# Layer-0 early edge octets normalised in pairs, and node-table statistics taken in two batches, with the DVE and ACT start-up order of the fast path rewritten

A Trainium2 kernel in raw Bass, reviewed for correctness before it was run.

## The reference

~~~python
import numpy as np
import jax
import jax.numpy as jnp
def _softmax(x, axis=-1):
    return jax.nn.softmax(x, axis=axis)
def _gelu(x):
    return jax.nn.gelu(x, approximate=True)
def _silu(x):
    return jax.nn.silu(x)
def _sigmoid(x):
    return jax.nn.sigmoid(x)
def _layernorm(x, axis=-1, eps=1e-05):
    m = jnp.mean(x, axis=axis, keepdims=True)
    v = jnp.var(x, axis=axis, keepdims=True)
    return (x - m) / jnp.sqrt(v + eps)
def _scatter_add(tgt, idx, src, axis=0):
    return tgt.at[idx].add(src)
def _segment_sum(src, seg, n):
    return jax.ops.segment_sum(src, seg, n)
kernel_name = 'mk_gnn_preln_d2_gnn_r16_502ddf'
def setup_inputs(seed: int=0):
    np.random.seed(seed)
    _w = jnp.asarray
    def _rec_inputs():
        import jax
        import jax.numpy as jnp
        _gk = jax.random.key(seed)
        x = -0.0003713 + 1 * jax.random.normal(jax.random.fold_in(_gk, 1), (6250, 128), jnp.float32)
        _s = jax.random.randint(jax.random.fold_in(_gk, 2), (50000,), 0, 6250, jnp.int32)
        _d = jax.random.randint(jax.random.fold_in(_gk, 3), (50000,), 0, 6250, jnp.int32)
        _loop = jnp.arange(6250, dtype=jnp.int32)
        src = jnp.concatenate([_s, _d, _loop])
        dst = jnp.concatenate([_d, _s, _loop])
        _o = jnp.argsort(dst, stable=True)
        src = src[_o]
        dst = dst[_o]
        edge_type_4 = jax.random.randint(jax.random.fold_in(_gk, 13), (106250,), 0, 4, jnp.int32)
        edge_weight = jax.random.uniform(jax.random.fold_in(_gk, 14), (106250,), jnp.float32, 0.0, 1)
        return (x, src, dst, edge_type_4, edge_weight)
    x, src, dst, edge_type_4, edge_weight = _rec_inputs()
    def _L0_gnn_setup():
        import jax, jax.numpy as jnp
        import numpy as np
        N_NODES = 6250
        N_EDGES = 100000
        D = 128
        key = jax.random.key(seed)
        k1, k2, k3, k4, k5, k6 = jax.random.split(key, 6)
        x = jax.random.normal(k1, (N_NODES, D), dtype=jnp.float32)
        W = jax.random.normal(k2, (D, D), dtype=jnp.float32) * (1.0 / np.sqrt(D))
        b = jax.random.normal(k3, (D,), dtype=jnp.float32) * 0.01
        edge_weight = jax.random.uniform(k4, (N_EDGES,), dtype=jnp.float32)
        src = jax.random.randint(k5, (N_EDGES,), 0, N_NODES, dtype=jnp.int32)
        dst = jnp.sort(jax.random.randint(k6, (N_EDGES,), 0, N_NODES, dtype=jnp.int32))
        return {'x': x, 'W': W, 'b': b, 'edge_weight': edge_weight, 'src': src, 'dst': dst}
    _L0_gnn_all = _L0_gnn_setup()
    _L0_gnn_in = {k: v for k, v in _L0_gnn_all.items() if k in ('W', 'b')}
    del _L0_gnn_all
    def _L1_gnn_setup():
        import jax, jax.numpy as jnp
        import numpy as np
        N_NODES = 3125
        N_EDGES = 40000
        HIDDEN = 128
        EDGE_TYPES = 4
        key = jax.random.key(seed)
        ks = jax.random.split(key, 12)
        H, T = (HIDDEN, EDGE_TYPES)
        s1 = 1.0 / np.sqrt(2 * H)
        s2 = 1.0 / np.sqrt(H)
        return {'x': jax.random.normal(ks[0], (N_NODES, H), dtype=jnp.float32), 'edge_index': jax.random.randint(ks[1], (2, N_EDGES), 0, N_NODES, dtype=jnp.int64), 'edge_type': jax.random.randint(ks[2], (N_EDGES,), 0, T, dtype=jnp.int64), 'W1': jax.random.uniform(ks[3], (T, 2 * H, H), jnp.float32, -s1, s1), 'b1': jax.random.uniform(ks[4], (T, H), jnp.float32, -s1, s1), 'W2': jax.random.uniform(ks[5], (T, H, H), jnp.float32, -s2, s2), 'b2': jax.random.uniform(ks[6], (T, H), jnp.float32, -s2, s2), 'W_ih': jax.random.uniform(ks[7], (3 * H, H), jnp.float32, -s2, s2), 'W_hh': jax.random.uniform(ks[8], (3 * H, H), jnp.float32, -s2, s2), 'b_ih': jax.random.uniform(ks[9], (3 * H,), jnp.float32, -s2, s2), 'b_hh': jax.random.uniform(ks[10], (3 * H,), jnp.float32, -s2, s2)}
    _L1_gnn_all = _L1_gnn_setup()
    _L1_gnn_in = {k: v for k, v in _L1_gnn_all.items() if k in ('W1', 'b1', 'W2', 'b2', 'W_ih', 'W_hh', 'b_ih', 'b_hh')}
    del _L1_gnn_all
    return {'x': x, 'src': src, 'dst': dst, 'edge_type_4': edge_type_4, 'edge_weight': edge_weight, 'L0_gnn_W': _L0_gnn_in['W'], 'L0_gnn_b': _L0_gnn_in['b'], 'L1_gnn_W1': _L1_gnn_in['W1'], 'L1_gnn_b1': _L1_gnn_in['b1'], 'L1_gnn_W2': _L1_gnn_in['W2'], 'L1_gnn_b2': _L1_gnn_in['b2'], 'L1_gnn_W_ih': _L1_gnn_in['W_ih'], 'L1_gnn_W_hh': _L1_gnn_in['W_hh'], 'L1_gnn_b_ih': _L1_gnn_in['b_ih'], 'L1_gnn_b_hh': _L1_gnn_in['b_hh']}
def reference(x, src, dst, edge_type_4, edge_weight, L0_gnn_W, L0_gnn_b, L1_gnn_W1, L1_gnn_b1, L1_gnn_W2, L1_gnn_b2, L1_gnn_W_ih, L1_gnn_W_hh, L1_gnn_b_ih, L1_gnn_b_hh):
    import jax
    import jax.numpy as jnp
    def _L0_gnn_ref(x, W, b, edge_weight, src, dst):
        import jax, jax.numpy as jnp
        import numpy as np
        N_NODES = 6250
        N_EDGES = 100000
        D = 128
        h = x @ W.T + b
        msgs = h[src] * edge_weight[:, None]
        out = jax.ops.segment_sum(msgs, dst, num_segments=N_NODES)
        return out
    def _L1_gnn_ref(x, edge_index, edge_type, W1, b1, W2, b2, W_ih, W_hh, b_ih, b_hh):
        import jax, jax.numpy as jnp
        import numpy as np
        N_NODES = 3125
        N_EDGES = 40000
        HIDDEN = 128
        EDGE_TYPES = 4
        num_nodes = x.shape[0]
        src, dst = (edge_index[0], edge_index[1])
        msg_input = jnp.concatenate([x[src], x[dst]], axis=1)
        n_types = W1.shape[0]
        msgs = jnp.zeros((msg_input.shape[0], x.shape[1]), dtype=x.dtype)
        for t in range(n_types):
            h = jax.nn.relu(msg_input @ W1[t] + b1[t])
            m = h @ W2[t] + b2[t]
            msgs = msgs + jnp.where((edge_type == t)[:, None], m, jnp.zeros((), x.dtype))
        agg = jax.ops.segment_sum(msgs, dst, num_segments=num_nodes)
        gi = agg @ W_ih.T + b_ih
        gh = x @ W_hh.T + b_hh
        i_r, i_z, i_n = jnp.split(gi, 3, axis=1)
        h_r, h_z, h_n = jnp.split(gh, 3, axis=1)
        r = jax.nn.sigmoid(i_r + h_r)
        z = jax.nn.sigmoid(i_z + h_z)
        n = jnp.tanh(i_n + r * h_n)
        return (1.0 - z) * n + z * x
    edge_index = jnp.stack([src, dst])
    h = jnp.maximum(_layernorm(x, axis=-1), 0.0)
    x = x + _L0_gnn_ref(h, L0_gnn_W, L0_gnn_b, edge_weight, src, dst)
    h = jnp.maximum(_layernorm(x, axis=-1), 0.0)
    x = x + _L1_gnn_ref(h, edge_index, edge_type_4, L1_gnn_W1, L1_gnn_b1, L1_gnn_W2, L1_gnn_b2, L1_gnn_W_ih, L1_gnn_W_hh, L1_gnn_b_ih, L1_gnn_b_hh)
    return x
_drawn_inputs = setup_inputs
def setup_inputs(seed=0):
    import zlib
    import numpy as np
    out = dict(_drawn_inputs(seed))
    spreads = {}
    factors = {'L1_gnn_b1': 7.402, 'L1_gnn_b_ih': 8.0, 'L1_gnn_b_hh': 8.0}
    for name, (base, spread) in spreads.items():
        noise = np.random.default_rng([zlib.crc32(name.encode()), seed]).standard_normal(out[name].shape)
        drawn = base * np.exp(spread * noise) if base else spread * noise
        out[name] = jnp.asarray(drawn.astype(out[name].dtype))
    for name, factor in factors.items():
        out[name] = (out[name] * factor).astype(out[name].dtype)
    return out
~~~

## The kernel before

This version passed the check below.

Parts that the change does not touch are left out, as marked.

~~~python
from contextlib import ExitStack
import math
import numpy as np
import concourse.bass as bass
from concourse import mybir
from concourse.alu_op_type import AluOpType as ALU
F32 = mybir.dt.float32
BF16 = mybir.dt.bfloat16
I32 = mybir.dt.int32
U8 = mybir.dt.uint8
ACT = mybir.ActivationFunctionType
AX = mybir.AxisListType.X
P = 128
WIN = 32
GT = 4
PR = 2
GP = GT // PR
NG = 4
UT = GT * NG
CW = 125
LAG = 3
FAR = 1.0e6
EPS = 1e-5
MAGIC = 12582912.0
def gnn_program(nc, x, src, dst, etype, eweight, W0, b0, W1, b1, W2, b2, Wih, Whh, bih, bhh, out):
    N, D = x.shape
    E = src.shape[0]
    T = W1.shape[0]
    KEYS = WIN * T
    NCH = N // CW
    NTILE = -(-E // P)
    NB = -(-NTILE // UT)
    NT = NB * UT
    NBLK = 4
    PB = NT // PR // NBLK
    NCOL = NT + UT
    NW = -(-N // WIN)
    NPAD = NW * WIN
    LASTB = NPAD - WIN
    PIECES = ((0, 16), (16, 32), (32, NCH))
    NPC = len(PIECES)
    assert NBLK * PB * PR == NT and PB <= P
    TO = NBLK * PR
    OCT = TO * P
    HROWS, SG, DROP = 18, 2, 25
    OW = OCT // SG
    SEG = OW + DROP
    SEG1 = SEG + 1
    ROWE = SG * SEG
    NR = HROWS + -(-(E - HROWS * OCT) // ROWE)
    LASTE = E - HROWS * OCT - (NR - 1 - HROWS) * ROWE
    TAIL = LASTE - SEG
    FT = NR * TO
    EC = HROWS * TO
    NTF = (NR - 1) * TO + (SG - 1) * OW // P + -(-TAIL // P)
    assert SG == 2 and 0 < TAIL <= OW and N * 2048 <= 1 << 24 and DROP < 32
    RATE0, RATE1 = P * N / E, SEG * P / OW * N / E
    BEHIND, SLOPE = 48.0, 1.11
    SHORT = EC * (RATE1 - RATE0)
    SLACK = SLOPE * BEHIND + N * (1.0 - SLOPE)
# ... lines 61 to 66 left out
    h0_tab = nc.dram_tensor("h0_tab", [N, D], F32).ap()
    p_tab = nc.dram_tensor("p_tab", [N, T * D], F32).ap()
    q_tab = nc.dram_tensor("q_tab", [NPAD, T * D], F32).ap()
    h_tab = nc.dram_tensor("h_tab", [NCH * P, CW], F32).ap()
    c_tab = nc.dram_tensor("c_tab", [NCH * T, CW], F32).ap()
    key_tab = nc.dram_tensor("key_tab", [FT * P], BF16).ap()
    base_tab = nc.dram_tensor("base_tab", [NR * (NBLK + 1)], I32).ap()
    a_tab = nc.dram_tensor("a_tab", [NCH * P, CW], F32).ap()
    p_rows = p_tab.rearrange("n (t d) -> (n t) d", t=T)
    q_rows = q_tab.rearrange("n (t d) -> (n t) d", t=T)
    with ExitStack() as ctx:
        def sb(name, shape, dt=F32):
            return ctx.enter_context(nc.sbuf_tensor(name, shape, dt))
        def sem(name):
            return ctx.enter_context(nc.semaphore(name))
        FW = D + 2 * T + 2
# ... lines 83 to 90 left out
        ECOL = NBLK * PR * P
# ... lines 92 to 94 left out
        HT = 3
# ... lines 96 to 134 left out
        G = sb("G", [P, NG, GT, D])
# ... lines 136 to 164 left out
        LIN = NCH * D
        x_rows = accs[0:CW, 0:LIN].rearrange("p (c d) -> p c d", d=D)
        TG = [(c, min(4, NCH - c)) for c in range(0, NCH, 4)]
# ... lines 168 to 174 left out
        HALVES = (slice(0, 112), slice(112, CW))
        cntb = sb("cntb", [T + 1, 2, CW])
        g_cnt = cntb[:, 0, :]
        NGRP = -(-NTF // GT)
        R0, R1 = 6, 12
        HR = 4
        NPAIR = NCH // 2
        NOCT = NR
# ... lines 183 to 186 left out
        next_t = nodehot[0:CW, :, :, :].rearrange("p a b n -> p (a b n)")[:, NOCT:2 * NOCT]
        def slot0(k):
            return accs[:, F0 + k * TO * FW:F0 + (k + 1) * TO * FW].rearrange("p (t f) -> p t f", f=FW)
        def ones_of(k):
            return accs[:, k * TO * CW:(k + 1) * TO * CW].rearrange("p (t n) -> p t n", n=CW)
        AF = Z0 + 16 * D
        RC = SG * SEG1
        K16 = AF + 9 * RC
        X1 = K16 + OCT // 2
        T_PIECES = ((0, 16), (16, 32), (32, 46), (46, NCH))
# ... lines 197 to 202 left out
            return (t if dt == F32 else t.bitcast(dt)).rearrange("p (g e) -> p g e", g=SG)
        dst_r, src_r, typ_r = (row_array(n, I32) for n in range(3))
        w_r, dif_r, loop_r, shift_r, word_r, wl_r = (row_array(n) for n in range(3, 9))
        src_f = row_array(8)
        pack_r = (row_array(0, I32), row_array(2, I32))
        moves_r, word_i, kv_i, tl_i = row_array(1, I32), row_array(6, I32), row_array(5, I32), row_array(4, I32)
        tl_r, key_r = row_array(0), row_array(1)
        hotT_i = hotT[:, :, :].rearrange("p a b -> p (a b)").bitcast(I32)
        word_t = src4_t
        EARLY = 9
        BEFORE = 2
        def gathered0(o, h):
            return 16 * sum(o_ * TO + t < NTF
                            for o_ in range(o % R0, o + 1, R0) for t in range(h * GT, (h + 1) * GT))
        def gathered1(g):
            return 16 * sum(g_ * GT + t < NTF for g_ in range(g % R1, g + 1, R1) for t in range(GT))
        key16 = accs[0:NR, K16:K16 + OCT // 2].bitcast(BF16)
        key_rows = [a[:, :, :, :].rearrange("p a b n -> p (a b n)").bitcast(BF16) for a in (nodew, nodehot)]
        h1_pair = h1b[:, 0:2, :].rearrange("p a n -> p (a n)")
        cnt_pair = cntb[0:T, :, :].rearrange("p a n -> p (a n)")
        free0 = G[:, :, :, :].rearrange("p a t d -> p (a t d)")
        sT = free0[:, 0:2 * CW]
        x_in = [free0[0:CW, (k + 1) * 2 * D:(k + 2) * 2 * D].rearrange("p (c d) -> p c d", c=2) for k in range(2)]
        est = [free0[:, 6 * D + k * TO * 6:6 * D + (k + 1) * TO * 6].rearrange("p (t k) -> p t k", k=6) for k in range(2)]
        e_shift, e_var, e_r, e_root, e_scale = ([free0[:, 7 * D + (2 * i + k) * TO:7 * D + (2 * i + k + 1) * TO]
                                                 for k in range(2)] for i in range(5))
        stats2 = free0[:, 8 * D:8 * D + 12].rearrange("p (c k) -> p c k", k=6)
        rs2 = free0[:, 8 * D + 12:8 * D + 14]
        h_in = [free0[0:CW, 8 * D + 16 + k * 2 * D:8 * D + 16 + (k + 1) * 2 * D].rearrange("p (c d) -> p c d", c=2) for k in range(2)]
        hot_st = hot[0:CW, :, :, :].rearrange("p a b k -> p a (b k)")
        def p_st(c):
            return hot_st[:, 2, :] if c == NCH - 1 else (st[0:CW, 1, :], hot_st[:, 0, :])[c % 2]
        def q_st(c):
            return hot_st[:, 3, :] if c == NCH - 1 else (st[0:CW, 2, :], hot_st[:, 1, :])[c % 2]
        def slot1(k):
            if k < NG:
                return G[:, k]
            if k < 2 * NG:
                return edge0[:, (k - NG) * GT * D:(k - NG + 1) * GT * D].rearrange("p (t d) -> p t d", d=D)
# ... lines 242 to 245 left out
        pb = [ctx.enter_context(nc.psum_tensor(f"bank{i}", [P, 512], F32)) for i in range(8)]
# ... lines 247 to 281 left out
        MD = Steps("mid_d", "x1 stats mean eps inv twice half rstd h q")
        MA = Steps("mid_a", "sums cnt x1 sqrt hT p zero")
        MP = Steps("mid_p", "agg hT p q")
        UD = Steps("upd_d", "rh pre diff zdiff new out")
        UA = Steps("upd_a", "agg r z n")
        UP = Steps("upd_p", "agg gates outT")
        RING = NG
# ... lines 289 to 292 left out
        LR = 96
# ... lines 294 to 311 left out
        ROWS_IN = 5 * 16
# ... lines 313 to 318 left out
        EDGES_IN = 3 * 16
        EDGE_BANK = (6, 4, 6, 4, 6, 4)
        EARLY_BANK = (6, 7, 6)
        iota_p = pb[1][:, 0:P]
        SUM_BANK = (0, 2, 3)
        turn_bank = pb[6]
        PQ_BANK = (5, 7)
        WLOADS = 4 * 16
        W12_IN = 4 * 16
        def sp_edges(eng):
            eng.wait_ge(s["prep"], 2)
            eng.wait_ge(s["preC"], 1)
            eng.wait_ge(s["typ_in"], ROWS_IN)
            load_edges(eng, src, src_i, 1, "g_src_in")
# ... lines 333 to 352 left out
        def sp_table_rows(eng):
            for i, (a, b) in enumerate(T_PIECES):
                for h in HALVES:
                    eng.dma_start(t_rows[i][h], x_lin[h, a:b, :]).then_inc(s_t[i], 16)
        def sp_bases(eng):
            eng.wait_ge(s["prep"], 4)
# ... lines 359 to 372 left out
        def sp_x(eng):
            for h in range(2):
                for o in range(BEFORE):
                    eng.wait_ge(s_g0[o][h], 16 * GT)
            for i, (a, b) in enumerate(PIECES):
                for h in HALVES:
                    eng.dma_start(x_rows[h, a:b, :], x_lin[h, a:b, :]).then_inc(s_x[i], 16)
            eng.wait_ge(s["xs_pad"], 1)
            for a, b in PIECES:
                for h in HALVES:
                    eng.dma_start(xs[h, a:b, 0:D], x_mod[h, a:b, :]).then_inc(s["x_again"], 16)
        def act_prologue(eng):
            eng.dma_start(w_raw[:, 0, :], W0).then_inc(s["w0_in"], 16)
            eng.dma_start(b0bc[:, :], b0.rearrange("(a d) -> a d", a=1).to_broadcast([P, D])).then_inc(s["bias_in"], 16)
            eng.dma_start(b1r[:, :], b1.rearrange("(a t) d -> a (t d)", a=1).to_broadcast([P, T * D])).then_inc(s["bias_in"], 16)
            eng.wait_ge(s["const"], 5)
            def ld(to, ap):
# ... lines 390 to 403 left out
        def act_turned(eng, ks):
            for k in ks:
                n = TG[k][1]
                eng.wait_ge(s["tab_t"], k + 1)
                if k >= 4:
                    eng.wait_ge(s["tab_m"], k - 3)
                eng.activation(hot_rows[:, k % 4, 0:n * CW], pb[k % 2][:, 0:n * CW], ACT.Relu).then_inc(s["tab_c"], 1)
        def act_float(eng, k, a, a_i):
            eng.wait_ge(s[k], EDGES_IN)
# ... lines 413 to 418 left out
        def act_early(eng, n):
            to = (src_t[:, 0:EC], word_t[:, 0:EC], w2_t[:, 0:EC, 0])[n]
            eng.wait_ge(s["preT"], n + 1)
            eng.activation(early_columns(to), pb[EARLY_BANK[n]][:, 0:EC].rearrange("e (k p) -> e k p", k=TO), ACT.Copy).then_inc(s["preC"], 1)
        def act_late(eng):
            for n, (to, r) in enumerate(((word_t[:, EC:FT], HROWS), (w2_t[:, EC:FT, 0], HROWS), (w2_t[:, EC:FT, 1], HROWS),
# ... lines 425 to 431 left out
        def act_keys16(eng):
            eng.wait_ge(s["moved"], 2)
            eng.activation(key16.rearrange("p (g e) -> p g e", g=SG), key_r[:, :, 0:OW], ACT.Copy).then_inc(s["key16_in"], 1)
        def act_root(eng, b, here):
            cols = slice(*here)
            eng.wait_ge(s["stats0"], 3 * b + 1)
            eng.activation(sd0[:, cols], var0[:, cols], ACT.Sqrt).then_inc(s["sqrt0"], 1)
        def act_edges(eng, arrays):
            for n in arrays:
# ... lines 441 to 444 left out
                HK = NBLK * PR // 2
# ... lines 446 to 494 left out
        def pe_early(eng, n):
            a, k, v = ((src_f, "floats", 1), (word_r, "packed", 1), (w_r, "w_in", ROWS_IN))[n]
            eng.wait_ge(s[k], v)
            if n == 2:
                eng.wait_ge(s["preC"], 1)
            for k in range(TO):
                g, c = divmod(k * P, OW)
# ... lines 502 to 524 left out
        def pool_prologue(eng):
# ... lines 526 to 536 left out
            eng.memset(zrows, 0.0).then_inc(s["qpad"], 1)
            eng.memset(w2_t[:, 0:EC, 1], 0.0).then_inc(s["early_set"], 1)
            eng.memset(typ2[:, 0:EC, 1], float(T)).then_inc(s["early_set"], 1)
        def pool_sums(eng):
            eng.memset(xs[:, :, :], 0.0).then_inc(s["xs_pad"], 1)
        in_order = [0]
        def seq(eng, ins):
# ... lines 544 to 633 left out
        def dve_early(eng):
            eng.wait_ge(s["preC"], 2)
            unpack_words(eng, slice(0, EC), hotT_i[:, 1024:1024 + EC], hotT_i[:, 1024 + EC:1024 + 2 * EC])
        def dve_loops(eng):
# ... lines 638 to 640 left out
            seq(eng, eng.tensor_scalar(shift_r[:, :, here], shift_r[:, :, here], 0.0, float(DROP), ALU.max, ALU.min))
            eng.wait_ge(s["preC"], 1)
            eng.tensor_tensor(wl_r[:, :, here], loop_r[:, :, ahead], w_r[:, :, ahead], ALU.mult)
            seq(eng, eng.scalar_tensor_tensor(dif_r[:, :, here], typ_r[:, :, ahead], -float(T), loop_r[:, :, ahead], ALU.add, ALU.mult))
# ... lines 645 to 676 left out
        def dve_edge_pads(eng):
            for k, n in (("src_in", ROWS_IN - 16), ("typ_in", ROWS_IN), ("w_in", ROWS_IN)):
                eng.wait_ge(s[k], n)
            eng.wait_ge(s["preC"], 1)
            eng.memset(src_i[LR:PB, :, :], 0).then_inc(s["g_pads"], 1)
            eng.memset(dst_i[LR:PB, :, :], int(FAR)).then_inc(s["g_pads"], 1)
# ... lines 683 to 715 left out
        def shares(b):
            c0, c1 = PIECES[b]
            n = c1 - c0
            return range(c0, c0 + n * 7 // 16), range(c0 + n * 7 // 16, c0 + n * 11 // 16), range(c0 + n * 11 // 16, c1)
        def dve_stats(eng, here, rows_of, loaded):
            eng.wait_ge(loaded, 32)
            for c in range(*here):
                ins = eng.bn_stats(xstats[:, c, :], rows_of[:, c - here[0], :])
            seq(eng, ins)
        def dve_variance(eng, here):
            cols = slice(*here)
            sh, va, r = shift0[:, cols], var0[:, cols], rs0[:, cols]
# ... lines 728 to 732 left out
            seq(eng, eng.scalar_tensor_tensor(va, va, 1.0 / D, r, ALU.mult, ALU.add))
            eng.tensor_scalar(va, va, EPS, None, ALU.add).then_inc(s["stats0"], 1)
        def dve_scales(eng, b, here):
            cols = slice(*here)
            sh, va, r, q = shift0[:, cols], var0[:, cols], rs0[:, cols], sd0[:, cols]
# ... lines 738 to 741 left out
            seq(eng, eng.reciprocal(r, q))
            eng.scalar_tensor_tensor(sh, sh, -1.0, r, ALU.mult, ALU.mult).then_inc(s["stats0"], 1)
            eng.tensor_scalar(q, r, 2.0, None, ALU.mult).then_inc(s["stats0"], 1)
        def act_normalize(eng, b):
            eng.wait_ge(s["stats0"], 3 * b + 3)
            for c in shares(b)[0]:
                ins = eng.activation(x_rows[:, c, :], x_rows[:, c, :], ACT.Relu, bias=shift0[:, c:c + 1], scale=sd0[:, c:c + 1])
            ins.then_inc(s["norm0_a"], 1)
        def scaled(eng, b, share):
            eng.wait_ge(s["stats0"], 3 * b + 3)
            for c in share:
                ins = eng.tensor_scalar(x_rows[:, c, :], x_rows[:, c, :], sd0[:, c:c + 1], shift0[:, c:c + 1],
# ... lines 754 to 759 left out
        def dve_table(eng, ks):
            eng.wait_ge(s["bias_in"], 32)
            for k in ks:
                n = TG[k][1]
# ... lines 764 to 804 left out
        X_AGAIN = 2 * NPC * 16
# ... lines 806 to 846 left out
        def l0_pool(eng):
# ... lines 848 to 856 left out
            def step(j, n, q, w, left):
# ... lines 858 to 860 left out
                for t in range(GT):
                    k = g.slot * GT + t
                    eng.indirect_dma_start(G[:, g.slot, t, :], None, h0_tab,
                                           bass.IndirectOffsetOnAxis(rowno[:, 0, k:k + 1], 0)).then_inc(s_g0[g.slot + BEFORE][0], 16)
            layer(eng, step, lambda c, pairs, k: None, sweep_end=sweep_end)
        def l0_dve(eng):
# ... lines 867 to 872 left out
            eng.wait_ge(s["zero"], 1)
            def hots(g):
                cols = bass.ds(g.col, GT)
                eng.wait_ge(*grp("out0", g, NG))
                eng.tensor_tensor(typew[:, g.slot, :, 0:T], mid(iota[:, 0:T], GT), bcast(typ_g[:, cols], T), ALU.is_equal)
                eng.tensor_copy(typew[:, g.slot, :, T:T + 1], w_g[:, cols].unsqueeze(2))
                eng.tensor_tensor(nodehot[:, g.slot], mid(iota[:, 0:WIN], GT), bcast(rel_g[:, cols], WIN),
                                  ALU.is_equal).then_inc(s["dv0"], 1)
                eng.wait_ge(s["dv0"], g.gi + 1)
                eng.tensor_tensor(nodew[:, g.slot], nodehot[:, g.slot], bcast(w_g[:, cols], WIN),
                                  ALU.mult).then_inc(s["hot0"], 1)
            AHEAD = 2
# ... lines 885 to 949 left out
        def l0_pe(eng):
# ... lines 951 to 955 left out
            def step(j, n, q, w, left):
                g = Group(j, n, q)
                eng.wait_ge(*grp("hot0", g))
                eng.wait_ge(s_g0[g.slot + BEFORE][0], g.gathered)
                pairs_in(eng, "acc0", g, back=1)
                o = pb[g.two]
# ... lines 962 to 1007 left out
        ALL_STORED = 16 + 16 * NCH
        def l1_pool(eng):
# ... lines 1010 to 1017 left out
            R = NW * NB * NG
# ... lines 1019 to 1029 left out
        def l1_sp(eng):
# ... lines 1031 to 1040 left out
            AHEAD = NG // 2
# ... lines 1042 to 1052 left out
            layer(eng, step, chunk, sweep_start)
            eng.wait_ge(s["upd_st"], 16 * NCH + 16)
        def l1_dve(eng):
            eng.sem_inc(s["hot1"], RING)
# ... lines 1057 to 1062 left out
            eng.wait_ge(s["zeroed"], 1)
            MA.wait(eng, "zero", NCH - 1)
            def hots(g):
                eng.wait_ge(*grp("out1", g, NG))
                eng.tensor_tensor(hot[:, g.slot], mid(iota[:, :], GT), bcast(key_t[:, bass.ds(g.col, GT)], KEYS),
# ... lines 1068 to 1114 left out
        def l1_act(eng):
# ... lines 1116 to 1123 left out
            def relu(g):
                eng.wait_ge(*grp("sum1", g))
                eng.activation(rows[:, g.two], rows[:, g.two], ACT.Relu).then_inc(s["relu1"], 1)
            def step(j, n, q, w, left):
                if 1 < left:
# ... lines 1129 to 1151 left out
        def l1_pe(eng):
# ... lines 1153 to 1155 left out
            R = NW * NT // PR
            sums_in(eng, "acc0", R)
            MD.wait(eng, "q", NCH - 1)
            MA.wait(eng, "p", NCH - 1)
            def turn(g):
                eng.wait_ge(*grp("hot1", g))
# ... lines 1162 to 1234 left out
        U_AGG, U_AGGC, U_GATE, U_RZ, U_PRE, U_TANH, U_NEW, U_OUT, U_ADD, U_ST = 1, 2, 3, 3, 4, 4, 5, 6, 7, 8
        SEEN0, WEIGHED0 = 3, 1
        UNITS = [range(0, 1)] + [range(2 * p - 1, 2 * p + 1) for p in range(1, NPAIR)] + [range(NCH - 1, NCH)]
        NUNIT = len(UNITS)
        LASTU = NUNIT - 1
        NSPREAD = LASTU - 2
# ... lines 1241 to 1244 left out
        STAGES = "tr sT w0 x1 hT h1 p pe q qe lt lc lw la".split()
        WIDE = (0, 1, 2, 3, 4, 5, 6, 7, 7, 8, 8, 9, 9, 10)
        NEARER = {0: (0, 0, 1, 1, 2, 2, 2, 3, 3, 4, 4, 5, 6, 7), 1: (0, 1, 1, 2, 2, 3, 3, 4, 4, 5, 5, 6, 6, 7),
                  2: (0, 1, 1, 2, 3, 3, 4, 5, 5, 6, 6, 7, 7, 8), 3: (0, 1, 1, 2, 3, 3, 4, 5, 5, 6, 6, 7, 7, 8),
                  4: (0, 1, 2, 2, 3, 4, 5, 6, 6, 7, 7, 8, 8, 9)}
        SPREAD = [{n: starts(u) + d for n, d in zip(STAGES, NEARER.get(NSPREAD - 1 - u, WIDE))} for u in range(NSPREAD)]
        assert all(b["p"] >= a["lc"] for a, b in zip(SPREAD, SPREAD[1:]))
        STEP_OF = {LASTU - 2: tuple(summed(LASTU - 2) + i for i in range(4)), LASTU - 1: (NOCT - 2, NOCT - 1),
# ... lines 1253 to 1260 left out
        LATE_AT = 13
        MOVES_AT = (2, 4, 6, 8, 10)
# ... lines 1263 to 1266 left out
        def octet_rows(eng, o, table):
            for t in range(TO):
# ... lines 1269 to 1271 left out
                eng.indirect_dma_start(slot0(o % R0)[:, t, 0:D], None, table,
                                       bass.IndirectOffsetOnAxis(src_t[:, k:k + 1], 0)).then_inc(s_g0[o % R0][t // GT], 16)
        def pool_first_octets(eng):
            eng.wait_ge(s["preC"], 1)
            for o in range(BEFORE):
                octet_rows(eng, o, x)
        def f0_pool(eng):
            for o in range(BEFORE, NOCT):
                if o >= R0:
                    eng.wait_ge(s["out0"], o - R0 + 1)
                if o == EARLY:
                    eng.wait_ge(s["tab"], 32 * len(T_PIECES))
                if o == HROWS:
                    eng.wait_ge(s["unpacked"], 1)
                octet_rows(eng, o, x if o < EARLY else h0_tab)
        def f0_dve(eng):
            eng.wait_ge(s["preC"], 3)
            eng.wait_ge(s["early_set"], 2)
            eng.wait_ge(s["xs_pad"], 1)
            eng.tensor_copy(iota_p, iota[:, :]).then_inc(s["iota_set"], 1)
            eng.wait_ge(s["iota_set"], 1)
            eng.wait_ge(s["bias_in"], 32)
            var2, sq2, r2 = mv2[0:CW, :, 1], sd2[0:CW, :], rs2[0:CW, :]
            def hots(o):
                cols, G0 = slice(o * TO, (o + 1) * TO), slot0(o % R0)
                if o >= HR:
                    eng.wait_ge(s["out0"], o - HR + 1)
                eng.tensor_copy(G0[:, :, D + 2 * T:FW], w2_t[:, cols, :])
                eng.tensor_tensor(G0[:, :, D:D + 2 * T].rearrange("p t (h k) -> p t h k", h=2),
                                  iota_p[:, 0:T].unsqueeze(1).unsqueeze(1).to_broadcast([P, TO, 2, T]),
                                  typ2[:, cols, :].unsqueeze(3).to_broadcast([P, TO, 2, T]), ALU.is_equal)
                eng.tensor_tensor(ones_of(o % HR), mid(iota_p[:, 0:CW], TO), bcast(rel_t[:, cols], CW),
                                  ALU.is_equal).then_inc(s["hot0"], 1)
            def edge_stats(o):
                b = o % 2
                sh, va, r = e_shift[b], e_var[b], e_r[b]
                for h in range(2):
                    eng.wait_ge(s_g0[o % R0][h], gathered0(o, h))
                if o >= 2:
                    eng.wait_ge(s["dv0"], 2 * o - 2)
                for t in range(TO):
                    ins = eng.bn_stats(est[b][:, t, :], slot0(o % R0)[:, t, 0:D])
                seq(eng, ins)
                mean_e, m2_e, mean_o, m2_o = (est[b][:, :, i] for i in (1, 2, 4, 5))
                eng.tensor_tensor(sh, mean_e, mean_o, ALU.add)
                eng.scalar_tensor_tensor(va, m2_e, EPS * D, m2_o, ALU.add, ALU.add)
                seq(eng, eng.tensor_tensor(r, mean_e, mean_o, ALU.subtract))
                seq(eng, eng.scalar_tensor_tensor(r, r, 0.25, r, ALU.mult, ALU.mult))
                eng.scalar_tensor_tensor(va, va, 1.0 / D, r, ALU.mult, ALU.add).then_inc(s["e_var"], 1)
            def edge_scales(o):
                b = o % 2
                sh, va, r, q, sc = e_shift[b], e_var[b], e_r[b], e_root[b], e_scale[b]
                eng.wait_ge(s["e_root"], o + 1)
                seq(eng, eng.tensor_tensor(r, q, q, ALU.mult))
                seq(eng, eng.tensor_tensor(r, r, va, ALU.add))
                seq(eng, eng.reciprocal(r, r))
                seq(eng, eng.tensor_tensor(r, r, q, ALU.mult))
                seq(eng, eng.scalar_tensor_tensor(sc, r, 2.0, w2_t[:, o * TO:(o + 1) * TO, 0], ALU.mult, ALU.mult))
                eng.scalar_tensor_tensor(sh, sh, -0.5, sc, ALU.mult, ALU.mult).then_inc(s["e_scale"], 1)
            def loop_rows(p):
                eng.wait_ge(s["acc0"], summed(p))
                eng.wait_ge(s_hl[p % 2], 16 * (p // 2 + 1))
                c0, c1 = UNITS[p][0], chunks_to(p)
                for k, c in enumerate(UNITS[p]):
                    eng.scalar_tensor_tensor(xs[0:CW, c, 0:D], h_in[p % 2][:, k, :], xs[0:CW, c, FW - 1:FW], xs[0:CW, c, 0:D],
                                             ALU.mult, ALU.add)
                eng.tensor_tensor(xs[0:CW, c0:c1, D:D + T], xs[0:CW, c0:c1, D:D + T], xs[0:CW, c0:c1, D + T:D + 2 * T], ALU.add)
                eng.tensor_tensor(xs[0:CW, c0:c1, FW - 2:FW - 1], xs[0:CW, c0:c1, FW - 2:FW - 1], xs[0:CW, c0:c1, FW - 1:FW],
                                  ALU.add).then_inc(s["c_lp"], 1)
# ... lines 1341 to 1394 left out
            def gather_sums(o, b):
                eng.wait_ge(s["out0"], o + 1)
                if o:
                    eng.wait_ge(s["acc0"], o)
                got = pb[SUM_BANK[o % len(SUM_BANK)]][0:CW, 0:FW]
                for n, m in ((0, from_t), (1, next_t)):
                    a = xs[0:CW, bass.ds(b + n, 1), :].rearrange("p a f -> p (a f)")
                    ins = eng.scalar_tensor_tensor(a, got, m[:, o:o + 1], a, ALU.mult, ALU.add)
                ins.then_inc(s["acc0"], 1)
            for o in range(-SEEN0, STEPS0):
                if 0 <= o + WEIGHED0 < EARLY:
                    edge_stats(o + WEIGHED0)
                if o + SEEN0 < NOCT:
                    hots(o + SEEN0)
                if 0 <= o + WEIGHED0 < EARLY:
                    edge_scales(o + WEIGHED0)
                if 0 <= o + 2 < len(T_PIECES):
                    dve_scales(eng, o + 2, T_PIECES[o + 2])
                if o + 3 < len(T_PIECES):
                    dve_stats(eng, T_PIECES[o + 3], t_rows[o + 3], s_t[o + 3])
                    dve_variance(eng, T_PIECES[o + 3])
                if 1 <= o <= NOCT:
                    if o == 1:
                        eng.wait_ge(s["basein"], 16)
                    if (o - 1) % 4 == 0:
                        first = bases(eng, NR * NBLK + o - 1, 4, NCH - 1)
                    gather_sums(o - 1, first[(o - 1) % 4])
                if o in MOVES_AT:
                    dve_move(eng, MOVES_AT.index(o))
                if o == MOVES_AT[-1] + 1:
                    dve_moved(eng)
                if o == LATE_AT + 1:
                    dve_late(eng)
                for p in spread("tr", o):
                    loop_rows(p)
                for p in spread("qe", o):
                    q_out(p)
# ... lines 1432 to 1437 left out
                for p, i in units_at(o):
                    if i == 0:
# ... lines 1440 to 1444 left out
                        if p == LASTU:
                            q_out(p - 1)
                            loop_messages(p - 1)
                    if i == 2 and p != LASTU - 1:
                        q_out(p)
                        loop_messages(p)
        def f0_act(eng):
            ZW = -(-(NPAD * T - Z0) // NUNIT)
            def zero(ap):
                eng.activation(ap, nought[0:ap.shape[0], :].to_broadcast([ap.shape[0], ap.shape[1]]), ACT.Copy).then_inc(s["zeroed"], 1)
            def edge_root(o):
                eng.wait_ge(s["e_var"], o + 1)
                eng.activation(e_root[o % 2], e_var[o % 2], ACT.Sqrt).then_inc(s["e_root"], 1)
            def weigh_early(o):
                G0, sh, sc = slot0(o % R0), e_shift[o % 2], e_scale[o % 2]
                eng.wait_ge(s["e_scale"], o + 1)
                for t in range(TO):
                    ins = eng.activation(G0[:, t, 0:D], G0[:, t, 0:D], ACT.Relu, bias=sh[:, t:t + 1], scale=sc[:, t:t + 1])
                    if t % GT == GT - 1:
                        ins.then_inc(s["dv0"], 1)
            def weigh(o):
                G0 = slot0(o % R0)
                for h in range(2):
                    eng.wait_ge(s_g0[o % R0][h], gathered0(o, h))
                    for t in range(h * GT, (h + 1) * GT):
                        k, row = o * TO + t, G0[:, t, 0:D]
                        if k >= NTF:
                            continue
                        ins = eng.activation(G0[:, t, 0:D], row, ACT.Copy, scale=w2_t[:, o * TO + t, 0:1])
                    ins.then_inc(s["dv0"], 1)
            def table_root(i):
                if i < len(T_PIECES):
                    act_root(eng, i, T_PIECES[i])
            def table_rows_normal(i):
                eng.wait_ge(s["stats0"], 3 * i + 3)
                for c in range(*T_PIECES[i]):
                    row = t_rows[i][:, c - T_PIECES[i][0], :]
                    ins = eng.activation(row, row, ACT.Relu, bias=shift0[:, c:c + 1], scale=sd0[:, c:c + 1])
                ins.then_inc(s["norm0_a"], 1)
            def sums_out(p):
                eng.wait_ge(s["c_tr"], p + 1)
                if p:
                    eng.wait_ge(s["c_w0"], p)
                n = len(UNITS[p]) * CW
# ... lines 1489 to 1491 left out
            def root(p):
                eng.wait_ge(s["c_var"], p + 1)
                eng.activation(sd2[0:CW, :], mv2[0:CW, :, 1], ACT.Sqrt).then_inc(s["c_sqrt"], 1)
            def hidden(p):
                eng.wait_ge(s["c_hT"], p + 1)
# ... lines 1497 to 1499 left out
                n = len(UNITS[p]) * CW
                eng.activation(h1_pair[:, h_cols(p)], pb[4][:, 0:n], ACT.Relu, scale=2.0).then_inc(s["c_h1"], 1)
            def p_out(p):
                eng.wait_ge(s["c_p"], p + 1)
                eng.wait_ge(s["st_p"], UNITS[p][0] * 32 + 16)
                if p == 0:
                    eng.wait_ge(s["key_st"], 16)
                    eng.wait_ge(s["tab"], 32 * len(T_PIECES))
                for c in UNITS[p]:
                    if 2 <= c < NCH - 1:
# ... lines 1510 to 1518 left out
                    eng.wait_ge(s["c_lt"], c + 1)
                    if p:
                        eng.wait_ge(s["c_lw"], p)
                    eng.activation(mT[:, c - UNITS[p][0], :], pb[PQ_BANK[c % 2]][:, 0:T * CW], ACT.Copy).then_inc(s["c_lc"], 1)
            def loops_out(p):
                eng.wait_ge(s["c_lw"], p + 1)
                eng.wait_ge(s["st_a"], p * 16 + 16)
                n = len(UNITS[p]) * CW
                eng.activation(a_out[:, p % 2, 0:n], loop_out[:, 0:n], ACT.Copy).then_inc(s["c_la"], 1)
            table_root(0)
            table_root(1)
            table_rows_normal(0)
            for o in range(-WEIGHED0, STEPS0):
                if o == EARLY:
                    eng.wait_ge(s["tab"], 32 * len(T_PIECES))
                if o == LATE_AT - 1:
                    act_keys16(eng)
                if o == LATE_AT:
                    act_late(eng)
                for p in spread("lc", o):
                    loop_copies(p)
                for p in spread("la", o):
# ... lines 1541 to 1552 left out
                        if p == LASTU:
                            p_out(p - 1)
                        root(p)
                    if i == 1:
                        hidden(p)
                        if p != LASTU - 1:
                            p_out(p)
                    if i == 3:
                        loop_copies(p)
                if o + WEIGHED0 < EARLY:
                    edge_root(o + WEIGHED0)
                    weigh_early(o + WEIGHED0)
                elif o + WEIGHED0 < NOCT:
                    weigh(o + WEIGHED0)
                if o + 3 <= len(T_PIECES):
                    table_root(o + 3)
                    table_rows_normal(o + 2)
            eng.wait_ge(s["out0"], NOCT)
            clear_part(LASTU - 1)
            clear_part(LASTU)
            zero(accs[:, 0:F0])
            zero(accs[:, F0:Z0])
            loops_out(LASTU - 2)
            for p in (LASTU - 1, LASTU):
                loop_copies(p)
                loops_out(p)
        def f0_pe(eng):
            eng.wait_ge(s["preC"], 3)
            eng.wait_ge(s["sets"], 1)
            eng.wait_ge(s["w0_set"], 1)
            turns, loop_sums, products = [0], [0], [0]
            def octet(o):
# ... lines 1585 to 1588 left out
                for t in range(last + 1):
                    if t % GT == 0:
                        eng.wait_ge(s["dv0"], 2 * o + 1 + t // GT)
                    ins = eng.matmul(pb[SUM_BANK[o % len(SUM_BANK)]][0:CW, 0:FW], ones_of(o % HR)[:, t, :], slot0(o % R0)[:, t, :],
                                     start=t == 0, stop=t == last)
# ... lines 1594 to 1700 left out
        def f0_sp(eng):
# ... lines 1702 to 1713 left out
            for i, (a, b) in enumerate(T_PIECES):
                eng.wait_ge(s["norm0_a"], i + 1)
                for h in HALVES:
                    eng.dma_start(h0_lin[h, a:b, :], t_rows[i][h]).then_inc(s["tab"], 16)
            eng.wait_ge(s["tab"], 32 * len(T_PIECES))
            h0_rows_of(0)
            h0_rows_of(1)
# ... lines 1721 to 1772 left out
        PQ_STORED = 16 + 32 * NCH
        def f1_pool(eng):
            eng.wait_ge(s["out0"], NOCT)
            eng.wait_ge(s["unpacked"], 2)
            eng.wait_ge(s["st_p"], PQ_STORED)
            for g in range(NGRP):
                if g == 2 * NG:
                    eng.wait_ge(s["c_lw"], NUNIT)
                if g == 2 * NG + 2:
                    eng.wait_ge(s["c_lt"], NCH)
                if g >= R1:
                    eng.wait_ge(s["out1"], g - R1 + 1)
# ... lines 1785 to 1790 left out
        def f1_sp(eng):
# ... lines 1792 to 1806 left out
            eng.wait_ge(s["key_st"], 16)
            eng.wait_ge(s["acc0"], NOCT)
            keys_of(0)
            keys_of(1)
# ... lines 1811 to 1830 left out
        def f1_dve(eng):
            dve_gate_bias(eng)
            for k in ("st_p", "st_q"):
                eng.wait_ge(s[k], PQ_STORED)
            def hots(g):
                if g >= NG:
                    eng.wait_ge(s["out1"], g - NG + 1)
# ... lines 1838 to 1870 left out
            def add_up(g):
                if g == 0:
                    eng.wait_ge(s["zeroed"], 2)
                    eng.wait_ge(s["c_pe"], NCH)
                if g % NG == 0:
                    base[:] = bases(eng, g * GP, NG * GP)
# ... lines 1877 to 1898 left out
        def f1_act(eng):
            eng.activation(tiny[:, 1:2], tiny[:, 0:1], ACT.Sigmoid)
            def relu(g):
                eng.wait_ge(s["sum1"], g + 1)
                eng.activation(slot1(g % R1), slot1(g % R1), ACT.Relu).then_inc(s["relu1"], 1)
            def gates(u):
                eng.wait_ge(s["u_gate"], u + 1)
                if u:
                    eng.wait_ge(s["u_new"], u)
                eng.activation(r_n, of_r, ACT.Sigmoid, bias=brz[:, 0:1])
                eng.activation(z_n, of_z, ACT.Sigmoid, bias=brz[:, 1:2]).then_inc(s["u_rz"], 1)
            def tanh(u):
                eng.wait_ge(s["u_pre"], u + 1)
                eng.activation(n_n, d_n, ACT.Tanh, bias=bg[:, 2:3]).then_inc(s["u_tanh"], 1)
            eng.wait_ge(s["c_q"], NUNIT)
            for g in range(-1, STEPS1):
# ... lines 1915 to 1920 left out
        def f1_pe(eng):
            eng.wait_ge(s["acc0"], NOCT)
            for k, n in (("c_h1", NUNIT), ("c_pe", NCH), ("c_qe", NUNIT), ("c_lc", NCH), ("c_la", NUNIT)):
                eng.wait_ge(s[k], n)
# ... lines 1925 to 1998 left out
        def act_any_edges(eng):
            eng.wait_ge(s["early_set"], 2)
            act_float(eng, "g_src_in", src_a, src_i)
            for h in range(2):
                for o in range(BEFORE):
                    eng.wait_ge(s_g0[o][h], 16 * GT)
            act_edges(eng, range(1))
            act_float(eng, "g_typ_in", typ_a, typ_i)
# ... lines 2007 to 2045 left out
_INS = ["x", "src", "dst", "edge_type_4", "edge_weight", "L0_gnn_W", "L0_gnn_b", "L1_gnn_W1", "L1_gnn_b1", "L1_gnn_W2",
        "L1_gnn_b2", "L1_gnn_W_ih", "L1_gnn_W_hh", "L1_gnn_b_ih", "L1_gnn_b_hh"]
def kernel(**inputs):
# ... lines 2049 to 2052 left out
    for name in _INS:
        a = np.ascontiguousarray(inputs[name])
        arrays[f"in_{name}_dram"] = a
        args.append(nc.dram_tensor(f"in_{name}_dram", a.shape, mybir.dt.from_np(a.dtype), kind="ExternalInput").ap())
    out = nc.dram_tensor("out_0_dram", inputs["x"].shape, F32, kind="ExternalOutput").ap()
# ... lines 2058 to 2061 left out
~~~

## The change

The first octets of layer 0 are gathered from raw `x` and normalised per edge while the normalised node table is still being built. This version handles ten such octets instead of nine and computes their statistics two octets at a time, so each small DVE operation covers 16 columns instead of 8. The table's variance, root and scale steps run over two batches of 32 and 18 chunks instead of four pieces. The first statistics start as soon as the gathered rows and table rows land, ahead of the waits on constants, and ACT and DVE follow a hand-written start-up order before the steady loop.

~~~diff
--- before.py
+++ after.py
@@ -208,9 +208,11 @@
         moves_r, word_i, kv_i, tl_i = row_array(1, I32), row_array(6, I32), row_array(5, I32), row_array(4, I32)
         tl_r, key_r = row_array(0), row_array(1)
         hotT_i = hotT[:, :, :].rearrange("p a b -> p (a b)").bitcast(I32)
         word_t = src4_t
-        EARLY = 9
+        EARLY = 10
+        TWO = 2 * TO
+        T_BATCHES = ((0, 32), (32, NCH))
         BEFORE = 2
         def gathered0(o, h):
             return 16 * sum(o_ * TO + t < NTF
                             for o_ in range(o % R0, o + 1, R0) for t in range(h * GT, (h + 1) * GT))
@@ -222,14 +224,16 @@
         cnt_pair = cntb[0:T, :, :].rearrange("p a n -> p (a n)")
         free0 = G[:, :, :, :].rearrange("p a t d -> p (a t d)")
         sT = free0[:, 0:2 * CW]
         x_in = [free0[0:CW, (k + 1) * 2 * D:(k + 2) * 2 * D].rearrange("p (c d) -> p c d", c=2) for k in range(2)]
-        est = [free0[:, 6 * D + k * TO * 6:6 * D + (k + 1) * TO * 6].rearrange("p (t k) -> p t k", k=6) for k in range(2)]
-        e_shift, e_var, e_r, e_root, e_scale = ([free0[:, 7 * D + (2 * i + k) * TO:7 * D + (2 * i + k + 1) * TO]
-                                                 for k in range(2)] for i in range(5))
         stats2 = free0[:, 8 * D:8 * D + 12].rearrange("p (c k) -> p c k", k=6)
         rs2 = free0[:, 8 * D + 12:8 * D + 14]
         h_in = [free0[0:CW, 8 * D + 16 + k * 2 * D:8 * D + 16 + (k + 1) * 2 * D].rearrange("p (c d) -> p c d", c=2) for k in range(2)]
+        EST0 = 8 * D + 16 + 4 * D
+        est = [free0[:, EST0 + k * TWO * 6:EST0 + (k + 1) * TWO * 6].rearrange("p (t k) -> p t k", k=6) for k in range(2)]
+        e_shift, e_var, e_r, e_root, e_scale = ([free0[:, EST0 + (12 + 2 * i + k) * TWO:EST0 + (13 + 2 * i + k) * TWO]
+                                                 for k in range(2)] for i in range(5))
+        assert EST0 + 22 * TWO <= 16 * D and EARLY % 2 == 0
         hot_st = hot[0:CW, :, :, :].rearrange("p a b k -> p a (b k)")
         def p_st(c):
             return hot_st[:, 2, :] if c == NCH - 1 else (st[0:CW, 1, :], hot_st[:, 0, :])[c % 2]
         def q_st(c):
@@ -1284,14 +1288,8 @@
                 if o == HROWS:
                     eng.wait_ge(s["unpacked"], 1)
                 octet_rows(eng, o, x if o < EARLY else h0_tab)
         def f0_dve(eng):
-            eng.wait_ge(s["preC"], 3)
-            eng.wait_ge(s["early_set"], 2)
-            eng.wait_ge(s["xs_pad"], 1)
-            eng.tensor_copy(iota_p, iota[:, :]).then_inc(s["iota_set"], 1)
-            eng.wait_ge(s["iota_set"], 1)
-            eng.wait_ge(s["bias_in"], 32)
             var2, sq2, r2 = mv2[0:CW, :, 1], sd2[0:CW, :], rs2[0:CW, :]
             def hots(o):
                 cols, G0 = slice(o * TO, (o + 1) * TO), slot0(o % R0)
                 if o >= HR:
@@ -1301,34 +1299,44 @@
                                   iota_p[:, 0:T].unsqueeze(1).unsqueeze(1).to_broadcast([P, TO, 2, T]),
                                   typ2[:, cols, :].unsqueeze(3).to_broadcast([P, TO, 2, T]), ALU.is_equal)
                 eng.tensor_tensor(ones_of(o % HR), mid(iota_p[:, 0:CW], TO), bcast(rel_t[:, cols], CW),
                                   ALU.is_equal).then_inc(s["hot0"], 1)
-            def edge_stats(o):
-                b = o % 2
+            def pair_stats(q):
+                b = q % 2
                 sh, va, r = e_shift[b], e_var[b], e_r[b]
-                for h in range(2):
-                    eng.wait_ge(s_g0[o % R0][h], gathered0(o, h))
-                if o >= 2:
-                    eng.wait_ge(s["dv0"], 2 * o - 2)
-                for t in range(TO):
-                    ins = eng.bn_stats(est[b][:, t, :], slot0(o % R0)[:, t, 0:D])
+                if q >= 2:
+                    eng.wait_ge(s["dv0"], 4 * q - 4)
+                for k in range(2):
+                    o = 2 * q + k
+                    for h in range(2):
+                        eng.wait_ge(s_g0[o % R0][h], gathered0(o, h))
+                        for t in range(h * GT, (h + 1) * GT):
+                            ins = eng.bn_stats(est[b][:, k * TO + t, :], slot0(o % R0)[:, t, 0:D])
                 seq(eng, ins)
                 mean_e, m2_e, mean_o, m2_o = (est[b][:, :, i] for i in (1, 2, 4, 5))
                 eng.tensor_tensor(sh, mean_e, mean_o, ALU.add)
                 eng.scalar_tensor_tensor(va, m2_e, EPS * D, m2_o, ALU.add, ALU.add)
                 seq(eng, eng.tensor_tensor(r, mean_e, mean_o, ALU.subtract))
                 seq(eng, eng.scalar_tensor_tensor(r, r, 0.25, r, ALU.mult, ALU.mult))
                 eng.scalar_tensor_tensor(va, va, 1.0 / D, r, ALU.mult, ALU.add).then_inc(s["e_var"], 1)
-            def edge_scales(o):
-                b = o % 2
+            def pair_scales(p):
+                b = p % 2
                 sh, va, r, q, sc = e_shift[b], e_var[b], e_r[b], e_root[b], e_scale[b]
-                eng.wait_ge(s["e_root"], o + 1)
+                eng.wait_ge(s["e_root"], p + 1)
                 seq(eng, eng.tensor_tensor(r, q, q, ALU.mult))
                 seq(eng, eng.tensor_tensor(r, r, va, ALU.add))
                 seq(eng, eng.reciprocal(r, r))
                 seq(eng, eng.tensor_tensor(r, r, q, ALU.mult))
-                seq(eng, eng.scalar_tensor_tensor(sc, r, 2.0, w2_t[:, o * TO:(o + 1) * TO, 0], ALU.mult, ALU.mult))
+                seq(eng, eng.scalar_tensor_tensor(sc, r, 2.0, w2_t[:, p * TWO:(p + 1) * TWO, 0], ALU.mult, ALU.mult))
                 eng.scalar_tensor_tensor(sh, sh, -0.5, sc, ALU.mult, ALU.mult).then_inc(s["e_scale"], 1)
+            def table_stats(i):
+                for k, (a, b) in enumerate(T_PIECES):
+                    if T_BATCHES[i][0] <= a and b <= T_BATCHES[i][1]:
+                        eng.wait_ge(s_t[k], 32)
+                        for c in range(a, b):
+                            ins = eng.bn_stats(xstats[:, c, :], t_rows[k][:, c - a, :])
+                seq(eng, ins)
+                dve_variance(eng, T_BATCHES[i])
             def loop_rows(p):
                 eng.wait_ge(s["acc0"], summed(p))
                 eng.wait_ge(s_hl[p % 2], 16 * (p // 2 + 1))
                 c0, c1 = UNITS[p][0], chunks_to(p)
@@ -1400,26 +1408,41 @@
                 for n, m in ((0, from_t), (1, next_t)):
                     a = xs[0:CW, bass.ds(b + n, 1), :].rearrange("p a f -> p (a f)")
                     ins = eng.scalar_tensor_tensor(a, got, m[:, o:o + 1], a, ALU.mult, ALU.add)
                 ins.then_inc(s["acc0"], 1)
-            for o in range(-SEEN0, STEPS0):
-                if 0 <= o + WEIGHED0 < EARLY:
-                    edge_stats(o + WEIGHED0)
+            pair_stats(0)
+            table_stats(0)
+            eng.wait_ge(s["preC"], 3)
+            eng.wait_ge(s["early_set"], 2)
+            eng.wait_ge(s["xs_pad"], 1)
+            eng.tensor_copy(iota_p, iota[:, :]).then_inc(s["iota_set"], 1)
+            eng.wait_ge(s["iota_set"], 1)
+            eng.wait_ge(s["bias_in"], 32)
+            hots(0)
+            hots(1)
+            pair_scales(0)
+            pair_stats(1)
+            dve_scales(eng, 0, T_BATCHES[0])
+            hots(2)
+            hots(3)
+            pair_scales(1)
+            table_stats(1)
+            pair_stats(2)
+            dve_scales(eng, 1, T_BATCHES[1])
+            for o in range(1, STEPS0):
                 if o + SEEN0 < NOCT:
                     hots(o + SEEN0)
-                if 0 <= o + WEIGHED0 < EARLY:
-                    edge_scales(o + WEIGHED0)
-                if 0 <= o + 2 < len(T_PIECES):
-                    dve_scales(eng, o + 2, T_PIECES[o + 2])
-                if o + 3 < len(T_PIECES):
-                    dve_stats(eng, T_PIECES[o + 3], t_rows[o + 3], s_t[o + 3])
-                    dve_variance(eng, T_PIECES[o + 3])
                 if 1 <= o <= NOCT:
                     if o == 1:
                         eng.wait_ge(s["basein"], 16)
                     if (o - 1) % 4 == 0:
                         first = bases(eng, NR * NBLK + o - 1, 4, NCH - 1)
                     gather_sums(o - 1, first[(o - 1) % 4])
+                if o == 1:
+                    pair_scales(2)
+                if o % 2 and 3 <= (o + 3) // 2 < EARLY // 2:
+                    pair_stats((o + 3) // 2)
+                    pair_scales((o + 3) // 2)
                 if o in MOVES_AT:
                     dve_move(eng, MOVES_AT.index(o))
                 if o == MOVES_AT[-1] + 1:
                     dve_moved(eng)
@@ -1451,16 +1474,18 @@
         def f0_act(eng):
             ZW = -(-(NPAD * T - Z0) // NUNIT)
             def zero(ap):
                 eng.activation(ap, nought[0:ap.shape[0], :].to_broadcast([ap.shape[0], ap.shape[1]]), ACT.Copy).then_inc(s["zeroed"], 1)
-            def edge_root(o):
-                eng.wait_ge(s["e_var"], o + 1)
-                eng.activation(e_root[o % 2], e_var[o % 2], ACT.Sqrt).then_inc(s["e_root"], 1)
+            def pair_root(q):
+                eng.wait_ge(s["e_var"], q + 1)
+                eng.activation(e_root[q % 2], e_var[q % 2], ACT.Sqrt).then_inc(s["e_root"], 1)
             def weigh_early(o):
-                G0, sh, sc = slot0(o % R0), e_shift[o % 2], e_scale[o % 2]
-                eng.wait_ge(s["e_scale"], o + 1)
+                q, k = divmod(o, 2)
+                G0, sh, sc = slot0(o % R0), e_shift[q % 2], e_scale[q % 2]
+                eng.wait_ge(s["e_scale"], q + 1)
                 for t in range(TO):
-                    ins = eng.activation(G0[:, t, 0:D], G0[:, t, 0:D], ACT.Relu, bias=sh[:, t:t + 1], scale=sc[:, t:t + 1])
+                    c = k * TO + t
+                    ins = eng.activation(G0[:, t, 0:D], G0[:, t, 0:D], ACT.Relu, bias=sh[:, c:c + 1], scale=sc[:, c:c + 1])
                     if t % GT == GT - 1:
                         ins.then_inc(s["dv0"], 1)
             def weigh(o):
                 G0 = slot0(o % R0)
@@ -1471,13 +1496,11 @@
                         if k >= NTF:
                             continue
                         ins = eng.activation(G0[:, t, 0:D], row, ACT.Copy, scale=w2_t[:, o * TO + t, 0:1])
                     ins.then_inc(s["dv0"], 1)
-            def table_root(i):
-                if i < len(T_PIECES):
-                    act_root(eng, i, T_PIECES[i])
             def table_rows_normal(i):
-                eng.wait_ge(s["stats0"], 3 * i + 3)
+                batch = next(k for k, (a, b) in enumerate(T_BATCHES) if a <= T_PIECES[i][0] < b)
+                eng.wait_ge(s["stats0"], 3 * batch + 3)
                 for c in range(*T_PIECES[i]):
                     row = t_rows[i][:, c - T_PIECES[i][0], :]
                     ins = eng.activation(row, row, ACT.Relu, bias=shift0[:, c:c + 1], scale=sd0[:, c:c + 1])
                 ins.then_inc(s["norm0_a"], 1)
@@ -1524,11 +1547,27 @@
                 eng.wait_ge(s["c_lw"], p + 1)
                 eng.wait_ge(s["st_a"], p * 16 + 16)
                 n = len(UNITS[p]) * CW
                 eng.activation(a_out[:, p % 2, 0:n], loop_out[:, 0:n], ACT.Copy).then_inc(s["c_la"], 1)
-            table_root(0)
-            table_root(1)
+            pair_root(0)
+            act_root(eng, 0, T_BATCHES[0])
+            weigh_early(0)
+            weigh_early(1)
+            pair_root(1)
             table_rows_normal(0)
+            weigh_early(2)
+            weigh_early(3)
+            act_root(eng, 1, T_BATCHES[1])
+            pair_root(2)
+            table_rows_normal(1)
+            weigh_early(4)
+            table_rows_normal(2)
+            table_rows_normal(3)
+            weigh_early(5)
+            for q in range(3, EARLY // 2):
+                pair_root(q)
+                weigh_early(2 * q)
+                weigh_early(2 * q + 1)
             for o in range(-WEIGHED0, STEPS0):
                 if o == EARLY:
                     eng.wait_ge(s["tab"], 32 * len(T_PIECES))
                 if o == LATE_AT - 1:
@@ -1558,16 +1597,10 @@
                         if p != LASTU - 1:
                             p_out(p)
                     if i == 3:
                         loop_copies(p)
-                if o + WEIGHED0 < EARLY:
-                    edge_root(o + WEIGHED0)
-                    weigh_early(o + WEIGHED0)
-                elif o + WEIGHED0 < NOCT:
+                if EARLY <= o + WEIGHED0 < NOCT:
                     weigh(o + WEIGHED0)
-                if o + 3 <= len(T_PIECES):
-                    table_root(o + 3)
-                    table_rows_normal(o + 2)
             eng.wait_ge(s["out0"], NOCT)
             clear_part(LASTU - 1)
             clear_part(LASTU)
             zero(accs[:, 0:F0])
~~~

## The check

The check is the build for the chip, then a run in the instruction-level simulator with its race detector on. The run must end, and the outputs must be finite and agree with the reference within bounds. The ways it can end:

A. it passes
B. a data race: two accesses to the same memory (SBUF, PSUM or DRAM) that nothing orders, a PSUM bank conflict among them
C. a semaphore race: a wait that different increments can meet, or an increment or clear that is not ordered with a wait and can change what the wait sees
D. deadlock or hang: instructions wait on each other for ever, whether the build finds the cycle, the simulator stops, or the run times out
E. NaN or inf turns up in an output or on the way
F. wrong values: finite, but they differ from the reference by more than the check allows
G. a read of memory that was never written or still holds another tile's data, or an access out of bounds
H. the build refuses the kernel: no space, an operand or instruction that the hardware rules do not allow, or a check of the builder such as low-precision accumulation
I. the chip stops the program with an error

## The review, before the run

With the given shapes, NCH = 50, TO = 8, TWO = 16, NOCT = 100, R0 = 6 and HR = 4.

**Start-up order across DVE, ACT, PE and Pool (highest risk).** Traced by semaphore value:
- DVE `pair_stats(0)` needs only the gathers of octets 0 and 1, which `pool_first_octets` issues after `preC` 1.
- `pair_scales(0)` reads `w2_t`, and it stands after the moved `eng.wait_ge(s["preC"], 3)`.
- ACT then roots pair 0 and batch 0, weighs octets 0 and 1 (`dv0` = 4) and roots pair 1. `pair_scales(1)` needs `e_root` 2 and gets it.
- `act_root(eng, 1, ...)` needs `stats0` 4. DVE gives 1 + 2 for batch 0 and the fourth from `table_stats(1)`, which precedes `dve_scales(eng, 1, ...)`.
- `pair_stats(2)` waits `dv0` 4, which octets 0 and 1 supply.
- At o=1, `hots(4)` needs `out0` 1 (octet 0). `pair_scales(2)` needs `e_root` 3, and ACT's `pair_root(2)` precedes `weigh_early(4)`.
- At o=3, pair 3 needs `dv0` 8 and gathers 6 and 7 (`out0` 1 and 2).
- At o=5, pair 4 needs `dv0` 12 and gathers 8 and 9 (`out0` 3 and 4). `hots(8)` needs `out0` 5, which is octet 4 with `dv0` 10.

No cycle appears.

**ACT unit work delayed behind `weigh_early(9)`.** ACT now enters its loop only after DVE's o=5 pair. Unit 0 has 125 nodes. At about 60.2 nodes per octet and BEHIND = 48, it is summed after about 3 octets. If unit 0 starts at step 3, the WIDE offsets put `sT` on ACT step 4, `w0` on PE step 5 and `x1` on DVE step 6. DVE reaches pair 4 at step 5, ahead of `x1`, and PE has issued octet 4 by step 4. On that start the margin is thin, and `starts` is not shown, but it holds.

**Table completion.** `table_rows_normal(3)` precedes `weigh_early(5)` and needs `stats0` 6, given before the DVE loop. `norm0_a` still reaches 4 and `tab` reaches 128. Pool waits for `tab` at octet 10. `loop_rows(0)` waits on `s_hl`, which SP loads only after `tab`. All unit work therefore still follows the stores. Moving ACT's own `tab` wait from step 9 to step 10 leaves it ahead of `act_keys16` at 12.

**Double buffers by pair.** `pair_stats(q)` waits `4 * q - 4`, which is exactly the `dv0` count once both octets of pair q-2 are weighed. That covers ACT's reads of `e_shift` and `e_scale`. `pair_root(q)` overwrites `e_root` only after `e_var` q+1, which follows `pair_scales(q-2)` on DVE.

**Same-engine hazards.** The Trainium skill's VectorE page says that the DRAIN after every DVE op does not make a same-engine read-after-write safe. The chains keep `seq` at each dependent step. One `seq` after the last `bn_stats` covers the earlier ones through in-order completion, as before.

**Counts.** Two `dv0` increments per octet remain, in octet order, so PE's `2 * o + 1 + t // GT` still matches. `hot0` rises in order: four calls before the loop, then `hots(4)` at o=1. Pairs 0 to 4 are each handled once, because `(o + 3) // 2` yields only 3 and 4.

**Layout.** EST0 = 1552 and the scratch ends at 1904, below 2048. It lies past `h_in`, which ends at 1552. Layer 1 reuses `G` only after `out0` reaches NOCT, which follows the last weighing. `c = k * TO + t` and the `w2_t` slice agree. EC = 144 covers the 80 early columns.

**Numerics.** The formulas are unchanged. The edge weight is non-negative, so folding it inside the Relu remains valid. Every statistic column is written before it is read.

**Least trusted place:** the moved scratch at EST0 together with `pair_stats(0)` and `table_stats(0)` running before the constant waits. The definitions of `t_rows` and `xstats` are not shown. An alias with the tail of `G`, or with a buffer that a prologue engine still uses, would be a race. No visible line puts anything there, and the old scratch already lived in `G` beside the table rows.

Chances: A 76%, B 8%, C 2%, D 6%, E 1%, F 3%, G 2%, H 2%, I 0%.

Forecast: A.

## The result

The version passed the check. It also gave the right result on a Trainium2 chip.

## Why

The run ended with right values and no race report, and the chip agreed. The points below show which printed lines carry that.

**Start-up order between DVE and ACT.** ACT now weighs all ten early octets before its loop, so everything it needs until then must not depend on its loop.
- The last input is `pair_scales(4)`, which DVE issues at o=5, since `(o + 3) // 2` gives 3 at o=3 and 4 at o=5.
- That trip needs `out0` 5 for `hots(8)` and `gather_sums(4, ...)`. Octet 4 needs `dv0` 10, which `weigh_early(4)` gives before the `range(3, EARLY // 2)` loop starts.
- `pair_stats(4)` needs `dv0` 12 and the gathers of octets 8 and 9. Pool issues those at `out0` 3 and 4.
- Its `pair_scales(4)` needs `e_root` 5. ACT roots pair 4 after `weigh_early(7)`, which needs `e_scale` 4 from o=3.

Each of these waits is met by something earlier on another engine. The margin is about one step if unit 0 starts at step 3, as the review estimates. `starts` is left out, so the passing run settles this rather than the count.

A larger `EARLY` could break it. With `EARLY = 12`, pair 5 would fall at o=7 on DVE. On ACT, `weigh_early(10)` would stand before the loop that holds unit 0's `sums_out`. If DVE's x1 stage for unit 0 stands at step 6, it would wait through PE for that `sums_out`. ACT would wait for `e_scale` 6, which DVE issues only after x1. Not run.

**Pieces against batches.** `stats0` now reaches 6, three per batch, where four pieces used to make it 12. `act_root` waits `3 * b + 1` with the batch number, so 1 and 4. `table_rows_normal` maps the piece to its batch, so pieces 0 and 1 wait for 3 and pieces 2 and 3 wait for 6. With the old `3 * i + 3`, piece 2 would wait for 9, `norm0_a` would stop at 2, and `tab` would never reach 128. Not run.

**Pair buffers.** `eng.wait_ge(s["dv0"], 4 * q - 4)` equals the count once both octets of pair q-2 are weighed. A second path also orders this. DVE passes `pair_scales(q-1)` first, which needs `e_root` q, and ACT issues that root after weighing pair q-2. The printed order therefore does not rest on the `dv0` number alone.

`e_root` is safe the other way round: ACT writes it again only after `e_var` q+1, and `pair_scales(q-2)` precedes that on DVE.

**Scratch in `G`.** Pairing doubles the scratch to 22 × 16 = 352 columns. The old place, from column 768, had 256 columns before `stats2` at 1024. Packed there, it would end at 1120, over `stats2`, `rs2` and the first columns of `h_in[0]`. SP may load `h_in[0]` as soon as `tab` is full, while pairs 3 and 4 are still open. At `EST0` = 1552 the scratch starts where `h_in` ends and stops at 1904, which the new assert checks against 2048. Layer 1 writes `G` only after `out0` reaches `NOCT`.

**Column choice.** `c = k * TO + t` picks the odd octet's own eight columns, matching `est[b][:, k * TO + t, :]` and the `w2_t` slice. A bare `t` would scale odd octets with the even octet's statistics and give finite wrong values. Not run.

**Moved waits.** In the printed lines, `pair_stats(0)` and `table_stats(0)` take gathered rows and table rows from other engines, each behind its own semaphore. `preC` 3 still precedes `hots(0)` and the first read of `w2_t` in `f0_dve`.

The evidence does not settle where `t_rows` and `xstats` lie; it shows only that the detector saw no unordered access to them.

## On a chip

The Trainium skill's ScalarE page gives the `Sqrt` table a loose error budget, and a simulator pass alone need not show how a chip's root behaves. Before the edge weight, `pair_scales` computes 2q/(q² + v) from the root q and from v, the variance plus `EPS`, which cancels the root's error to first order. The chip run gave the right result.

## The review in hindsight

The forecast was right. The deciding step was the trace of the start-up order by semaphore value, above all "DVE reaches pair 4 at step 5, ahead of `x1`, and PE has issued octet 4 by step 4". That addressed a place where ACT's hoisted work could have waited on itself, and the review said that `starts` was not shown and the margin thin.

A small flaw remains. The review says the old scratch lived in `G` "beside the table rows", though it had just noted that `t_rows` is not shown; no printed line gives the place of the table rows, and the old columns say nothing of the new ones. Its finding that the `dv0` wait covers ACT's reads of `e_shift` and `e_scale` is right. The order of `pair_scales(q-1)` on DVE and the roots on ACT covers them a second time.

## What to carry to other kernels

When steps are batched, recompute every wait in the new unit on all engines, as with `stats0` falling from 12 to 6 here, and check that scratch which grows with the batch still ends before its neighbour. When work is hoisted ahead of an engine's loop, find every input it needs from other engines. Then check that each is supplied before its supplier's first wait on that loop, direct or through a third engine.
